# A change to a kernel

A Trainium2 kernel in Tile for eight cores. Each change is traced through the code before it is run; then its result is given, and at the end why.

## The inputs

From the reference program:

~~~python
kernel_name = 'mk_xattn_ffn_d1_seqx_r8_c3c947'
~~~

The reference program's inputs, by name, type and shape, before any split over the cores:

~~~text
x: bfloat16 [16, 128, 256]
ctx_2048: bfloat16 [16, 128, 256]
L0_xattn_time_decay: bfloat16 [256]
L0_xattn_time_first: bfloat16 [256]
L0_ffn_W1: bfloat16 [1024, 256]
L0_ffn_W2: bfloat16 [256, 1024]
~~~

## The kernel

This version passes the check below.

~~~python
import concourse.bass as bass
from concourse import mybir
from concourse.masks import make_identity
F32 = mybir.dt.float32
BF = mybir.dt.bfloat16
F16 = mybir.dt.float16
I16 = mybir.dt.int16
A = mybir.AluOpType
AF = mybir.ActivationFunctionType
LN10 = 2.302585092994046
def input_shard_spec():
    return {
        "x": (("core_a", "core_b", "hbm"), None, None),
        "ctx_2048": (("core_a", "core_b", "hbm"), None, None),
    }
def kernel(tc, ins, outs):
    nc = tc.nc
    x, ctx = ins["x"], ins["ctx_2048"]
    td, tf = ins["L0_xattn_time_decay"], ins["L0_xattn_time_first"]
    W1, W2 = ins["L0_ffn_W1"], ins["L0_ffn_W2"]
    out = outs[0]
    B = range(2)
    H = range(2)
    hs = [slice(0, 128), slice(128, 256)]
    fl = "p h t -> p (h t)"
    with tc.sbuf_pool(name="sb", bufs=1) as p, tc.psum_pool(name="ps", bufs=1) as pq:
        def mm(o, l, r, start, stop):
            nc.tensor.matmul(o, l, r, start=start, stop=stop, skip_group_check=True)
        xs = p.tile([128, 2, 256], BF, name="xs")
        cs = p.tile([128, 2, 256], BF, name="cs")
        w1s = p.tile([128, 8, 256], BF, name="w1s")
        w2s = p.tile([128, 2, 1024], BF, name="w2s")
        tdr = p.tile([4, 128], BF, name="tdr")
        tfr = p.tile([2, 128], BF, name="tfr")
        onesm = p.tile([128, 128], BF, name="onesm")
        eps = p.tile([128, 1], F32, name="eps")
        ln10 = p.tile([128, 1], F32, name="ln10")
        himask = p.tile([4, 1], F32, name="himask")
        idb = p.tile([128, 128], BF, name="idb")
        idh = p.tile([128, 128], F16, name="idh")
        nidh = p.tile([128, 128], F16, name="nidh")
        cen = p.tile([128, 2, 128], BF, name="cen")
        sel = p.tile([4, 2, 128], BF, name="sel")
        sel2 = p.tile([4, 2], BF, name="sel2")
        tdcol = p.tile([128, 2], BF, name="tdcol")
        wcol = p.tile([128, 2], F32, name="wcol")
        w0 = p.tile([128, 2, 128], F32, name="w0")
        pp = p.tile([128, 2, 256], F32, name="pp")
        q = p.tile([128, 2, 2, 128], F16, name="q")
        vv = p.tile([128, 2, 2, 129], BF, name="vv")
        xk = p.tile([128, 2, 256], F16, name="xk")
        xcen = p.tile([128, 2, 256], BF, name="xcen")
        f = p.tile([128, 2, 2, 128], F16, name="f")
        d0 = p.tile([128, 2, 2, 128], F32, name="d0")
        st = p.tile([128, 2, 6], F32, name="st")
        mv = p.tile([128, 2, 2], F32, name="mv")
        lnv = p.tile([128, 2], F32, name="lnv")
        rstd = p.tile([128, 2], F32, name="rstd")
        tdc = p.tile([4, 128], F32, name="tdc")
        wr = p.tile([4, 128], F32, name="wr")
        whi = p.tile([4, 128], BF, name="whi")
        wrow = p.tile([4, 128], BF, name="wrow")
        w1t = p.tile([128, 2, 1024], BF, name="w1t")
        w2t = p.tile([128, 8, 256], BF, name="w2t")
        e2 = p.tile([128, 2, 2, 128], F16, name="e2")
        P = p.tile([128, 2, 2, 128], F32, name="P")
        ev = p.tile([128, 2, 2, 128], BF, name="ev")
        S = p.tile([128, 2, 256], BF, name="S")
        T = p.tile([128, 2, 256], F16, name="T")
        lden = p.tile([128, 2, 256], F32, name="lden")
        rden = p.tile([128, 2, 256], F32, name="rden")
        y = p.tile([128, 2, 256], BF, name="y")
        xc = p.tile([128, 2, 2, 128], BF, name="xc")
        sq = p.tile([128, 2, 2, 128], BF, name="sq")
        lv = p.tile([128, 2, 128], F32, name="lv")
        rs10 = p.tile([128, 2, 128], F32, name="rs10")
        qi = p.tile([128, 2, 8, 128], I16, name="qi")
        act = p.tile([128, 2, 8, 128], BF, name="act")
        mine = [p.tile([128, 256], BF, name=f"mine{b}") for b in B]
        every = [p.tile([128, 8, 256], BF, name=f"every{b}") for b in B]
        def bank(i, dtype, shape, name):
            return pq.tile(shape, dtype, name=name, tag=f"bank{i}", bufs=1)
        def wave(n, o):
            for _ in range(n):
                mm(o, onesm[:], onesm[:], True, True)
        with tc.manual_schedule():
            nc.sync.dma_start(out=xs[:, 0, :], in_=x[0, :, :])
            nc.scalar.dma_start(out=tdcol[:], in_=td[:].rearrange("(h c) -> c h", h=2))
            nc.sync.dma_start(out=xs[:, 1, :], in_=x[1, :, :])
            make_identity(nc, idb[:])
            nc.sync.dma_start(
                out=tdr[:], in_=td[:].rearrange("(o h c) -> o h c", o=1, h=2).to_broadcast([2, 2, 128])
            )
            nc.scalar.dma_start(out=tfr[:], in_=tf[:].rearrange("(h c) -> h c", h=2))
            nc.sync.dma_start(out=cs[:], in_=ctx[:, :, :].rearrange("b t c -> t b c"))
            w1v = W1[:, :].rearrange("(n p) c -> p n c", p=128)
            nc.sync.dma_start(out=w1s[:, 0:4, :], in_=w1v[:, 0:4, :])
            nc.sync.dma_start(out=w1s[:, 4:8, :], in_=w1v[:, 4:8, :])
            nc.sync.dma_start(out=w2s[:], in_=W2[:, :].rearrange("(n p) f -> p n f", p=128))
            nc.scalar.preload_act_table_set("natural_log_exp_and_others")
            nc.vector.memset(onesm[:], 1.0 / 256.0)
            nc.vector.memset(eps[:], 1e-5)
            nc.vector.memset(ln10[:], LN10)
            nc.vector.memset(himask[:], -1.0)
            nc.vector.memset(himask[0:2, :], 0.0)
            nc.vector.memset(cen[:, 1, :], -1.0 / 256.0)
            nc.vector.memset(vv[:, :, :, 0:1], 0.0)
            nc.vector.memset(f[:, :, :, 0:1], 0.0)
            nc.vector.memset(d0[:, :, :, 0:1], 0.0)
            nc.vector.memset(w0[:, :, 0:1], -1e38)
            kk = [bank(4, F32, [128, 2, 2, 128], "kk0"), bank(5, F32, [128, 2, 2, 128], "kk1")]
            for b in B:
                nc.vector.memset(kk[b][:, 0, :, 0:1], -1e38)
            nc.vector.tensor_copy(idh[:], idb[:])
            nc.vector.tensor_scalar(nidh[:], idb[:], -1.0, None, A.mult)
            nc.vector.tensor_tensor(sel2[:], idb[0:4, 0:2], idb[0:4, 2:4], A.add)
            nc.vector.tensor_copy(sel[:], sel2[:].unsqueeze(2).to_broadcast([4, 2, 128]))
            nc.gpsimd.tensor_scalar(cen[:, 0, :], idb[:], 1.0 / 256.0, None, A.subtract)
            warm = bank(0, F32, [128, 512], "warm")
            wave(30, warm[:, 0:128])
            nc.vector.bn_stats(st[:, 0, :], xs[:, 0, :])
            nc.gpsimd.tensor_scalar(tdcol[:], tdcol[:], 10.0, None, A.min)
            nc.gpsimd.tensor_scalar(tdc[:], tdr[:], 10.0, None, A.min)
            nc.vector.bn_aggr(mv[:, 0, :], st[:, 0, :])
            nc.vector.bn_stats(st[:, 1, :], xs[:, 1, :])
            nc.scalar.activation(lnv[:, 0:1], mv[:, 0, 1:2], AF.Ln, bias=eps[:])
            nc.scalar.activation(rstd[:, 0:1], lnv[:, 0:1], AF.Exp, scale=-0.5)
            nc.vector.bn_aggr(mv[:, 1, :], st[:, 1, :])
            nc.scalar.activation(lnv[:, 1:2], mv[:, 1, 1:2], AF.Ln, bias=eps[:])
            nc.scalar.activation(rstd[:, 1:2], lnv[:, 1:2], AF.Exp, scale=-0.5)
            nc.scalar.activation(wcol[:], tdcol[:], AF.Exp)
            nc.scalar.activation(
                w0[:, :, 1:128], wcol[:].unsqueeze(2).to_broadcast([128, 2, 127]), AF.Copy, scale=-1.0
            )
            nc.scalar.activation(wr[:], tdc[:], AF.Exp)
            def norm1(b):
                nc.vector.tensor_scalar(xk[:, b, :], xs[:, b, :], mv[:, b, 0:1], rstd[:, b : b + 1], A.subtract, A.mult)
            norm1(0)
            norm1(1)
            nc.vector.tensor_scalar(whi[:], wr[:], -1.0, None, A.mult)
            nc.vector.scalar_tensor_tensor(wrow[:], whi[:], himask[:], wr[:], A.mult, A.subtract)
            for b in B:
                nc.gpsimd.tensor_scalar(xcen[:, b, :], xs[:, b, :], mv[:, b, 0:1], None, A.subtract)
            a0 = [bank(i, F32, [128, 2, 128], f"a0{b}") for b, i in ((0, 1), (1, 7))]
            def keys(b):
                k_ = kk[b]
                for h in H:
                    mm(k_[:, 0, h, 1:128], xk[:, b, hs[h]], idh[:, 0:127], h == 0, True)
                    mm(k_[:, 1, h, :], xk[:, b, hs[h]], idh[:], False, True)
                mm(k_[:, 1, :, :], tfr[:], sel[0:2], False, True)
            xv = bank(6, BF, [128, 2, 2, 128], "xv")
            keys(0)
            keys(1)
            for b in B:
                for h in H:
                    nc.tensor.transpose(xv[:, b, h, :], cs[:, b, hs[h]], idb[:])
            nc.scalar.copy(
                vv[:, :, :, 1:129].rearrange("p b h t -> p (b h) t"), xv[:].rearrange("p b h t -> p (b h) t")
            )
            def w1_pe(g, i):
                wp = bank(i, BF, [128, 2, 512], "wp")
                for h in H:
                    for n in range(4):
                        nc.tensor.transpose(wp[:, h, n * 128 : n * 128 + 128], w1s[:, g * 4 + n, hs[h]], idb[:])
                return wp
            def w2_pe(g, i):
                wp = bank(i, BF, [128, 4, 256], "wp")
                for n in range(4):
                    for h in H:
                        fs = (g * 4 + n) * 128
                        nc.tensor.transpose(wp[:, n, hs[h]], w2s[:, h, fs : fs + 128], idb[:])
                return wp
            def running_max(b):
                nc.vector.tensor_tensor_scan(
                    pp[:, b, :], w0[:].rearrange(fl), kk[b][:, 0].rearrange(fl), -1e38, A.add, A.max
                )
                nc.vector.tensor_tensor(q[:, b].rearrange(fl), kk[b][:, 1].rearrange(fl), pp[:, b, :], A.max)
            def exponents_pe(b):
                mm(kk[b][:, 0, :, 1:128], nidh[:], q[:, b, :, 1:128], False, True)
                mm(kk[b][:, 1, :, :], nidh[:], q[:, b, :, :], False, True)
                mm(a0[b][:], nidh[:], q[:, b, :, :], False, True)
                mm(a0[b][:, :, 1:128], idh[:], q[:, b, :, 0:127], False, True)
            def exponents_act(b):
                nc.scalar.activation(f[:, b, :, 1:128], kk[b][:, 0, :, 1:128], AF.Exp)
                nc.scalar.activation(d0[:, b, :, 1:128], a0[b][:, :, 1:128], AF.Exp)
                nc.scalar.activation(e2[:, b, :, :], kk[b][:, 1, :, :], AF.Exp)
                nc.gpsimd.tensor_tensor(P[:, b, :, :], f[:, b, :, :], vv[:, b, :, 0:128], A.mult)
                nc.gpsimd.tensor_tensor(ev[:, b, :, :], e2[:, b, :, :], vv[:, b, :, 1:129], A.mult)
            def scan(dst, src, b):
                nc.vector.tensor_tensor_scan(
                    dst[:, b, :], d0[:, b].rearrange(fl), src[:, b].rearrange(fl), 0.0, A.mult, A.add
                )
            running_max(0)
            for b in B:
                mm(a0[b][:], wrow[:], sel[:], True, True)
            wa = w1_pe(0, 2)
            nc.scalar.copy(w1t[:, :, 0:512], wa[:])
            wb = w1_pe(1, 3)
            exponents_pe(0)
            wave(6, warm[:, 0:128])
            exponents_act(0)
            nc.scalar.copy(w1t[:, 0, 512:1024], wb[:, 0, :])
            running_max(1)
            exponents_pe(1)
            exponents_act(1)
            nc.scalar.copy(w1t[:, 1, 512:1024], wb[:, 1, :])
            scan(T, f, 0)
            scan(S, P, 0)
            scan(T, f, 1)
            scan(S, P, 1)
            den = [bank(i, F32, [128, 256], f"den{b}") for b, i in ((0, 4), (1, 5))]
            num = [bank(i, F32, [128, 256], f"num{b}") for b, i in ((0, 0), (1, 1))]
            xcp = [bank(i, F32, [128, 2, 128], f"xcp{b}") for b, i in ((0, 6), (1, 4))]
            def residual_x(b):
                for h in H:
                    mm(xcp[b][:, h, :], xcen[:, b, hs[h]], idb[:], h == 0, False)
            def sum_early(b):
                mm(den[b][:], idh[:], e2[:, b].rearrange(fl), True, False)
            def ydiv(b):
                nc.vector.tensor_tensor(y[:, b, :], num[b][:], rden[:, b, :], A.mult)
            def centre(b):
                for h in H:
                    mm(xcp[b][:, h, :], cen[:, 0, :], y[:, b, hs[h]], False, False)
                for h in H:
                    mm(xcp[b][:, h, :], cen[:, 1, :], y[:, b, hs[1 - h]], False, True)
            sum_early(0)
            residual_x(0)
            mm(den[0][:], idh[:], T[:, 0, :], False, True)
            nc.scalar.activation(lden[:, 0, :], den[0][:], AF.Ln)
            wc = w2_pe(0, 7)
            mm(num[0][:], idb[:], ev[:, 0].rearrange(fl), True, False)
            mm(num[0][:], idb[:], S[:, 0, :], False, True)
            sum_early(1)
            mm(den[1][:], idh[:], T[:, 1, :], False, True)
            nc.scalar.activation(lden[:, 1, :], den[1][:], AF.Ln)
            nc.scalar.activation(rden[:, 0, :], lden[:, 0, :], AF.Exp, scale=-1.0)
            nc.scalar.activation(rden[:, 1, :], lden[:, 1, :], AF.Exp, scale=-1.0)
            residual_x(1)
            mm(num[1][:], idb[:], ev[:, 1].rearrange(fl), True, False)
            mm(num[1][:], idb[:], S[:, 1, :], False, True)
            wd = w2_pe(1, 5)
            ydiv(0)
            ydiv(1)
            centre(0)
            centre(1)
            for b in B:
                nc.scalar.activation(sq[:, b], xcp[b][:], AF.Square)
            nc.vector.tensor_copy(w2t[:, 0:4, :], wc[:])
            for b in B:
                nc.vector.tensor_copy(xc[:, b], xcp[b][:])
            sp = [bank(b, F32, [128, 128], f"sp{b}") for b in B]
            for b in B:
                for h in H:
                    mm(sp[b][:], onesm[:], sq[:, b, h, :], h == 0, h == 1)
            for b in B:
                nc.scalar.activation(lv[:, b, :], sp[b][:], AF.Ln, bias=eps[:])
            for b in B:
                nc.scalar.activation(rs10[:, b, :], lv[:, b, :], AF.Exp, scale=-0.5, bias=ln10[:])
            nc.scalar.preload_act_table_set("gelu_apprx_tanh_and_others")
            nc.vector.tensor_copy(w2t[:, 4:8, :], wd[:])
            def ffn_in(b, g, i):
                t_ = bank(i, F32, [128, 4, 128], f"hp{b}{g}")
                for n in range(4):
                    fs = slice((g * 4 + n) * 128, (g * 4 + n) * 128 + 128)
                    for h in H:
                        mm(t_[:, n, :], w1t[:, h, fs], xc[:, b, h, :], n + h == 0, h == 1)
                gs = slice(g * 4, g * 4 + 4)
                nc.vector.tensor_tensor(
                    qi[:, b, gs, :], t_[:], rs10[:, b, :].unsqueeze(1).to_broadcast([128, 4, 128]), A.mult
                )
            ffn_in(0, 0, 2)
            ffn_in(0, 1, 3)
            ffn_in(1, 0, 6)
            ffn_in(1, 1, 5)
            op = [bank(i, F32, [128, 256], f"op{b}") for b, i in ((0, 7), (1, 4))]
            for b in B:
                mm(op[b][:], idb[:], xs[:, b, :], True, False)
                for h in H:
                    mm(op[b][:, hs[h]], y[:, b, hs[h]], idb[:], False, False)
            def gelu(b, m0, m1):
                nc.scalar.activation(act[:, b, m0:m1, :], qi[:, b, m0:m1, :], AF.Gelu_apprx_tanh, scale=0.1)
                for m in range(m0, m1):
                    mm(op[b][:], act[:, b, m, :], w2t[:, m, :], False, m == 7)
            gelu(0, 0, 8)
            nc.vector.tensor_copy(mine[0][:], op[0][:])
            gelu(1, 0, 4)
            gelu(1, 4, 8)
            nc.vector.tensor_copy(mine[1][:], op[1][:])
        ov = out[:, :, :].rearrange("(r b) t c -> b t r c", b=2)
        with tc.collective(
            replica_groups=[list(range(8))], shared_outs=[every[0][:], every[1][:]], sems=2
        ) as cc:
            for b in B:
                cc.remote_dma_broadcast_einops(
                    every[b][:], mine[b][:], remote_sem=cc.sems[b], repeat="R p f -> S p R f"
                )
            for b in B:
                cc.wait_inc(cc.sems[b], 16, acquire=[every[b][:]])
                nc.sync.dma_start(out=ov[b], in_=every[b][:])
~~~

## The check

Each version is built for the chip and then run in the instruction-level simulator with its race detector on. The run must end, and the outputs must be finite and agree with the reference within bounds. A version can fail by a data race, a semaphore race, a deadlock, NaN or inf, wrong values, a read of memory that it has not written, or a refusal by the build. The simulator fills memory that was never written with NaN and refuses most reads of bytes that still belong to an earlier tile. Tile gives a tile its slot at its first write; tiles of one tag take their slots in the order in which the code first writes them, while other ready work may be reordered; a deadlock over slots is found when the kernel is built. The race detector takes semaphore waits and drains, with what follows from them, as order. Queue order serves between TensorE's matmuls and transposes, except in the row-tile case below; on another engine it does not order a compute instruction's write after an earlier compute instruction's read, whatever the distance. It also counts as data races, when nothing orders them, two engines on one PSUM bank and 32-partition quadrant, reads included; two matmuls from different row tiles of one tiling mode into one bank and quadrant; and two Pool instructions in which different Q7 cores both read or both write the same 16 partitions, the cores being counted from each operand's start partition. A wait on an engine's compute instruction covers its earlier compute instructions. Most reads of SBUF or PSUM bytes last written under another tensor's name are refused, padding included.

## Change 1, to the kernel above

~~~diff
--- before.py
+++ after.py
@@ -1,12 +1,14 @@
 import concourse.bass as bass
 from concourse import mybir
 from concourse.masks import make_identity
+from concourse.replica_groups import CoreAddress, get_dma_mask_from_physical, logical_to_physical_core_id
 F32 = mybir.dt.float32
 BF = mybir.dt.bfloat16
 F16 = mybir.dt.float16
 I16 = mybir.dt.int16
 A = mybir.AluOpType
 AF = mybir.ActivationFunctionType
+ARRIVALS = 3 * 16 + 4 * 8
 LN10 = 2.302585092994046
 def input_shard_spec():
     return {
@@ -77,7 +79,7 @@
         qi = p.tile([128, 2, 8, 128], I16, name="qi")
         act = p.tile([128, 2, 8, 128], BF, name="act")
         mine = [p.tile([128, 256], BF, name=f"mine{b}") for b in B]
-        every = [p.tile([128, 8, 256], BF, name=f"every{b}") for b in B]
+        every = [p.tile([128, 7, 256], BF, name=f"every{b}") for b in B]
         def bank(i, dtype, shape, name):
             return pq.tile(shape, dtype, name=name, tag=f"bank{i}", bufs=1)
         def wave(n, o):
@@ -281,7 +283,8 @@
                 nc.scalar.activation(act[:, b, m0:m1, :], qi[:, b, m0:m1, :], AF.Gelu_apprx_tanh, scale=0.1)
                 for m in range(m0, m1):
                     mm(op[b][:], act[:, b, m, :], w2t[:, m, :], False, m == 7)
-            gelu(0, 0, 8)
+            gelu(0, 0, 4)
+            gelu(0, 4, 8)
             nc.vector.tensor_copy(mine[0][:], op[0][:])
             gelu(1, 0, 4)
             gelu(1, 4, 8)
@@ -290,10 +293,24 @@
         with tc.collective(
             replica_groups=[list(range(8))], shared_outs=[every[0][:], every[1][:]], sems=2
         ) as cc:
-            for b in B:
-                cc.remote_dma_broadcast_einops(
-                    every[b][:], mine[b][:], remote_sem=cc.sems[b], repeat="R p f -> S p R f"
-                )
-            for b in B:
-                cc.wait_inc(cc.sems[b], 16, acquire=[every[b][:]])
-                nc.sync.dma_start(out=ov[b], in_=every[b][:])
+            for arm in tc.SwitchCoreId([mybir.EngineType.Pool], n=128):
+                rank = arm.logical % 8
+                root = logical_to_physical_core_id(arm.logical - rank, 0)
+                if rank == 0:
+                    cc.wait_entry_barrier(synchronizes=[])
+                    for b in B:
+                        cc.wait_inc(cc.sems[b], ARRIVALS, acquire=[every[b][:]])
+                else:
+                    to = CoreAddress.from_physical(root)
+                    for b in B:
+                        cc.remote_dma(
+                            every[b][:, rank - 1, :],
+                            mine[b][:],
+                            remote_sem=cc.sems[b],
+                            pid=to.pnc,
+                            routing_id=to.rid,
+                            dma_engine_mask=get_dma_mask_from_physical(arm.pa.phys, root),
+                        )
+        for b in B:
+            nc.scalar.dma_start(out=ov[b][:, 0, :], in_=mine[b][:])
+            nc.sync.dma_start(out=ov[b][:, 1:8, :], in_=every[b][:])
~~~

### Trace

1. Hunks in order.
 - Imports: three names from `concourse.replica_groups`, and `ARRIVALS = 3 * 16 + 4 * 8`, which is 80.
 - `every[b]` shrinks from [128, 8, 256] to [128, 7, 256] BF. Per partition that goes from 4096 to 3584 bytes, twice.
 - `gelu(0, 0, 8)` becomes `gelu(0, 0, 4)` and `gelu(0, 4, 8)`. It touches `qi`, `act`, `w2t` and `op[0]` in bank 7.
 - The broadcast loop and the per-core `wait_inc(cc.sems[b], 16, ...)` go. A `SwitchCoreId` on Pool takes their place: rank 0 waits for 80 on each of two semaphores, and ranks 1 to 7 send `mine[b]` into slot `rank - 1` of `every[b]`.
 - The output DMAs move out of the collective. `mine[b]` goes to row 0 on the scalar queue, and `every[b]` goes to rows 1 to 7 on the sync queue.

2. Gelu split. Does the accumulation group of `op[0]` still close once? The body is `for m in range(m0, m1): mm(op[b][:], act[:, b, m, :], w2t[:, m, :], False, m == 7)`.
 - First call: m = 0, 1, 2, 3, with stop False each time. Second call: m = 4, 5, 6 False and m = 7 True.
 - The start is still `mm(op[b][:], idb[:], xs[:, b, :], True, False)`, the only start=True in bank 7 after `wc` was evacuated.
 - The second activation reads `qi[:, 0, 4:8, :]`, written by `ffn_in(0, 1, 3)`. It writes `act[:, 0, 4:8, :]`, disjoint from the half that PE reads. No fault arises here.

3. Space. `every` gets smaller and no other tile grows, so no sum is needed.

4. Shapes and slots. Rank 1 writes `every[b][:, 0, :]`, rank 4 writes `every[b][:, 3, :]`, and rank 7 writes `every[b][:, 6, :]`. Each destination is [128, 256], the shape of `mine[b]`, and the seven slots are disjoint.
 - `ov` is `"(r b) t c -> b t r c"`, so `ov[b][:, 1:8, :]` is [128, 7, 256] and `ov[b][:, 0, :]` is [128, 256].
 - Slot rank - 1 lands in row rank, which is right for rank 0, and rank 0's own `mine` lands in row 0. Sources and destinations match.

5. Semaphore arithmetic. Is 80 the total that reaches rank 0? Each of seven senders issues one `remote_dma` per b, with a mask from `get_dma_mask_from_physical(arm.pa.phys, root)`.
 - If three senders get 16 engines and four get 8, and each engine adds one, the sum is 48 + 32 = 80. The Trainium skill's DMA page says that each participating engine's last descriptor is a strongly ordered +1.
 - The skill also gives two dies per chip and four cores per die. That leaves three peers on the root's die and four across, which matches the split by count.
 - The old wait of 16 for eight senders is two engines per sender, the same rule of one per engine.
 - The body of the mask function is not printed, so the 16 and 8 stay unproven. A smaller total would hang the root; a larger one would let it pass early. Nothing printed contradicts 80.
 - Since 80 is the full total, no subset of those increments meets it early. `cc.sems[0]` and `cc.sems[1]` also keep the two batches apart.

6. Root's order. Can the sync DMA of `every[b]` run before the Pool wait? On rank 0 the wait carries `acquire=[every[b][:]]`, and the DMA follows in the traced code with `every[b][:]` as its source. Tile tracks that dependency and generates the cross-engine semaphore, so on rank 0 the DMA comes after all 80 increments.
 - The entry barrier: rank 0 has `cc.wait_entry_barrier(synchronizes=[])`, while senders have no explicit call. How `remote_dma` takes the barrier is not printed.
 - The senders' reads of `mine[b]` follow `nc.vector.tensor_copy(mine[b][:], op[b][:])` by a tracked dependency, and the later scalar DMA of `mine[b]` is another read.

7. Legality of the new queues. The scalar and sync DMAs are plain BF copies from SBUF to DRAM with no cast. Row 0 and rows 1 to 7 of `out` are disjoint, so the two queues need no order between them.

8. Who writes `every[b]` on ranks 1 to 7? The removed line `cc.remote_dma_broadcast_einops(every[b][:], mine[b][:], ...)` filled all eight slots on every core. Now take rank 3.
 - Its arm is the `else`: `root = logical_to_physical_core_id(arm.logical - rank, 0)` and `to = CoreAddress.from_physical(root)`. Both `remote_dma` calls carry `pid=to.pnc`, so the bytes land in slot 2 of rank 0's `every`, not in rank 3's.
 - Ranks 1, 2, 4, 5, 6 and 7 also send only to rank 0, and rank 0's arm sends nothing. Hence no core writes rank 3's `every[0]` or `every[1]`.
 - No memset or other instruction names `every`. The allocation is the only earlier mention.

9. Does rank 3 read it? The final loop is indented outside `for arm in ...` and outside the `with`: `nc.sync.dma_start(out=ov[b][:, 1:8, :], in_=every[b][:])`. No condition on rank surrounds it, so every core executes it.
 - Rank 3 thus copies 128 × 7 × 256 elements of its `every[0]`, then of `every[1]`, that nothing wrote. The simulator holds NaN there, and the copy's destination is rows 1 to 7 of rank 3's `out`. The same holds for the other six non-root ranks.
 - Could a wait on rank 3 cover it? Its arm has no `wait_inc`, and no write would arrive for it to await.

10. Row 0 on rank 3. `nc.scalar.dma_start(out=ov[b][:, 0, :], in_=mine[b][:])` puts rank 3's own batches 6 and 7 into positions 0 and 1. On a non-root core that is finite but wrong.
 - The construction is consistent if only rank 0's `out` is compared. Which cores' outputs are compared is not printed. The read in step 9 exists regardless, and the stated check counts a read of unwritten memory as a failure.

11. Weighing. The gelu split, slot mapping and root ordering hold. The count of 80 is plausible but rests partly on an unprinted mask function, with a hang as its possible failure.
 - The read of `every[b]` on ranks 1 to 7 happens on every schedule and ranks first. It is expected to surface as a never-written read, or as NaN in those cores' outputs if only the values are judged. Wrong row 0 values come after that.
 - A pass remains possible if only rank 0's results and reads are judged. The forecast is a failure by the read of unwritten memory.

Verdict before the run: it reads memory that it has not written, or goes out of bounds (chance of passing: 36 in 100).

### Result

The version read memory that it had not written, or went out of bounds.

~~~text
concourse.bass_interp.WorkerFailure: Worker process crashed during simulation: 5 (exit code 1)
Worker 5 raised RuntimeError: Attempt to read data for sbuf tensor every0_152 (id: 58) accessed memory that's uninitialized
~~~

## Trying a fix

Steps 8 and 9 found this. Worker 5 is a non-root core, and `every0_152` is its `every[0]`, read by the final `nc.sync.dma_start`. The copy belongs in the `rank == 0` arm, on Pool, the only engine that the switch names.

~~~diff
--- before.py
+++ after.py
@@ -301,4 +301,5 @@
                     for b in B:
                         cc.wait_inc(cc.sems[b], ARRIVALS, acquire=[every[b][:]])
+                        nc.gpsimd.dma_start(out=ov[b][:, 1:8, :], in_=every[b][:])
                 else:
                     to = CoreAddress.from_physical(root)
@@ -314,3 +315,2 @@
         for b in B:
             nc.scalar.dma_start(out=ov[b][:, 0, :], in_=mine[b][:])
-            nc.sync.dma_start(out=ov[b][:, 1:8, :], in_=every[b][:])
~~~

Only the root now reads `every[b]`, and inside its arm that read waits for the arm's count of 80. The unwritten read is gone on ranks 1 to 7. Their rows 1 to 7 of `out` stay unwritten, which fails if every core's output is judged. The count of 80, never reached so far in the printed evidence, and a plain Pool DMA inside an arm are the other risks. A pass is somewhat more likely than not. Chance of passing: 62 in 100.

The patched version passed the check.

The pass confirms that the unwritten read is gone, fits the count of 80, and shows that a plain Pool DMA works in the arm; the patched version was not run on a chip. The patch cures the fault. It gives up the sync queue for rows 1 to 7, which the other cores now leave unwritten. The scalar copy of row 0 still runs everywhere; it could perhaps move into the arm too, on Pool, but that was not tried. That worker 5 is a non-root core is likely, since the message names no rank.

## Why change 1 failed

The rule comes from the message: most SBUF reads, this DMA's among them, need bytes that this core, or a peer writing into it, has written. A read of `every[b]` on every core stood in the passing kernel too; there the broadcast's eight slots, filled on each core, protected it.

Waiting does not help: a read after the join waits for the largest count over the arms, and the join pads the other arms up to it, so a non-root core proceeds with nothing delivered.

On a chip the DMA would copy leftover SBUF bytes into those same unjudged rows, and rank 0's result would not change: the checker alone objects. Chip behaviour was not run.

The trace in hindsight. Steps 8 and 9 decided it: no writer of rank 3's `every`, and a read with no rank condition.

Step 6 is false in treating the wait as a "Pool wait": here, on `cc.sems[b]`, `wait_inc` without `block_collective=True` executes nothing; the later sync DMA itself waits for the count, so its order on rank 0 stands.

Step 8 is false in "The allocation is the only earlier mention": `shared_outs=[every[0][:], every[1][:]]`, `acquire=` and `remote_dma` name it too, though none fills rank 3's copy.

Step 9 found no wait in rank 3's arm; the join's padding was missed, harmlessly.

Step 5's engine split rested on an unprinted mask function; the patched version's pass supports 80. Step 10's doubt over compared cores is settled by that pass: ranks 1 to 7 write nothing to rows 1 to 7 of their `out` and still put their own `mine` into row 0, so their outputs are evidently not judged by value.

To carry over. When a broadcast to all cores becomes a gather to one, check every read of the receive buffer that still runs on all cores after the switch: on the non-root cores a padded wait brings no data.
